# Layer norm, selective state-space scan and sign-weight feed-forward with residual

A Trainium2 kernel in raw Bass for eight cores, and a series of changes to it. Each change is traced through the code, then its result is given.

Each core handles two sequences as eight tiles of 512 tokens, with features on partitions and 16 channel blocks per tile. ACT computes most of the layer norm and the decay factors, POOL the scan inputs, DVE the recurrence in `ps_h` and its weighted sums, and PE the projections, the sign-weight matmuls into `ps_f` and the transposes into `ps_z`. Weights pass through a ring of `NWR` slots in `wr`: the first tile signs and stores them, later tiles reload them from `scr_w`. After the constants are set up, every step is a function placed at a numeric position by `at`, and the sorted positions fix the order in which instructions are issued. Cross-engine order comes from tokens in `tk`, each a semaphore and a count, which `need` turns into a wait when the engine has not already passed that count.

## The reference

~~~python
import numpy as np
import jax
import jax.numpy as jnp
def _softmax(x, axis=-1):
    return jax.nn.softmax(x, axis=axis)
def _gelu(x):
    return jax.nn.gelu(x, approximate=True)
def _silu(x):
    return jax.nn.silu(x)
def _sigmoid(x):
    return jax.nn.sigmoid(x)
def _layernorm(x, axis=-1, eps=1e-5):
    m = jnp.mean(x, axis=axis, keepdims=True)
    v = jnp.var(x, axis=axis, keepdims=True)
    return (x - m) / jnp.sqrt(v + eps)
def _scatter_add(tgt, idx, src, axis=0):
    return tgt.at[idx].add(src)
def _segment_sum(src, seg, n):
    return jax.ops.segment_sum(src, seg, n)
kernel_name = 'mk_prb_d1_jaxref_2048_e792ce'
def setup_inputs(seed: int = 0):
    np.random.seed(seed)
    _w = jnp.asarray
    def _L0_attn_setup():
        import jax, jax.numpy as jnp
        import numpy as np
        BSZ, T, D, N, R = (2, 2048, 2048, 16, 128)
        key = jax.random.key(seed)
        ks = jax.random.split(key, 5)
        x = jax.random.normal(ks[0], (BSZ, T, D), dtype=jnp.float32)
        W_xproj = jax.random.normal(ks[1], (R + 2 * N, D), dtype=jnp.float32) * 0.02
        W_dt = jax.random.normal(ks[2], (D, R), dtype=jnp.float32) * 0.02
        b_dt = jnp.exp(jax.random.uniform(ks[3], (D,), minval=np.log(0.001), maxval=np.log(0.1)).astype(jnp.float32))
        A_log = jax.random.normal(ks[4], (D, N), dtype=jnp.float32) * 0.01
        D_param = jnp.ones((D,), dtype=jnp.float32)
        return {'x': x, 'W_xproj': W_xproj, 'W_dt': W_dt, 'b_dt': b_dt, 'A_log': A_log, 'D_param': D_param}
    _L0_attn_in = _L0_attn_setup()
    def _L0_ffn_setup():
        import jax, jax.numpy as jnp
        import numpy as np
        @jax.custom_vjp
        def ste_sign(x):
            return jnp.sign(x)
        def _ste_fwd(x):
            return (jnp.sign(x), None)
        def _ste_bwd(_, g):
            return (g,)
        ste_sign.defvjp(_ste_fwd, _ste_bwd)
        D_MODEL = 2048
        D_HIDDEN = 8192
        key = jax.random.key(seed)
        k_x, k_up, k_dn = jax.random.split(key, 3)
        x = jax.random.normal(k_x, (2, 2048, D_MODEL), dtype=jnp.float32)
        up_weight = jax.random.normal(k_up, (D_HIDDEN, D_MODEL), dtype=jnp.float32) * 0.02
        down_weight = jax.random.normal(k_dn, (D_MODEL, D_HIDDEN), dtype=jnp.float32) * 0.02
        up_scale = jnp.ones((D_HIDDEN,), dtype=jnp.float32)
        down_scale = jnp.ones((D_MODEL,), dtype=jnp.float32)
        output_scale = jnp.ones((1,), dtype=jnp.float32)
        return {'x': x, 'up_weight': up_weight, 'down_weight': down_weight, 'up_scale': up_scale, 'down_scale': down_scale, 'output_scale': output_scale}
    _L0_ffn_in = _L0_ffn_setup()
    _d = {
        "L0_attn_x": _L0_attn_in["x"],
        "L0_attn_W_xproj": _L0_attn_in["W_xproj"],
        "L0_attn_W_dt": _L0_attn_in["W_dt"],
        "L0_attn_b_dt": _L0_attn_in["b_dt"],
        "L0_attn_A_log": _L0_attn_in["A_log"],
        "L0_attn_D_param": _L0_attn_in["D_param"],
        "L0_ffn_up_weight": _L0_ffn_in["up_weight"],
        "L0_ffn_down_weight": _L0_ffn_in["down_weight"],
        "L0_ffn_up_scale": _L0_ffn_in["up_scale"],
        "L0_ffn_down_scale": _L0_ffn_in["down_scale"],
        "L0_ffn_output_scale": _L0_ffn_in["output_scale"],
    }
    _x0 = _d["L0_attn_x"]
    _d["L0_attn_x"] = jax.random.normal(jax.random.fold_in(jax.random.key(seed), 1), (16, 2048, 2048), dtype=_x0.dtype)
    del _x0
    return _d
def reference(L0_attn_x, L0_attn_W_xproj, L0_attn_W_dt, L0_attn_b_dt, L0_attn_A_log, L0_attn_D_param, L0_ffn_up_weight, L0_ffn_down_weight, L0_ffn_up_scale, L0_ffn_down_scale, L0_ffn_output_scale):
    def _L0_attn_ref(x, W_xproj, W_dt, b_dt, A_log, D_param):
        import jax, jax.numpy as jnp
        import numpy as np
        BSZ, T, D, N, R = (2, 2048, 2048, 16, 128)
        r = W_dt.shape[1]
        n = A_log.shape[1]
        xz = jnp.einsum('btd,rd->btr', x, W_xproj)
        delta_r = xz[..., :r]
        B_mat = xz[..., r:r + n]
        C_mat = xz[..., r + n:]
        delta = jax.nn.softplus(jnp.einsum('btr,dr->btd', delta_r, W_dt) + b_dt)
        A = -jnp.exp(A_log)
        dA = jnp.exp(delta[..., None] * A)
        Bu = delta[..., None] * B_mat[:, :, None, :] * x[..., None]
        def step(h, inp):
            dA_t, Bu_t, C_t = inp
            h = dA_t * h + Bu_t
            y = jnp.sum(h * C_t[:, None, :], axis=-1)
            return (h, y)
        h0 = jnp.zeros((x.shape[0], x.shape[2], n), dtype=Bu.dtype)
        _, ys = jax.lax.scan(step, h0, (dA.swapaxes(0, 1), Bu.swapaxes(0, 1), C_mat.swapaxes(0, 1)))
        y = ys.swapaxes(0, 1)
        return y + x * D_param
    def _L0_ffn_ref(x, up_weight, down_weight, up_scale, down_scale, output_scale):
        import jax, jax.numpy as jnp
        import numpy as np
        @jax.custom_vjp
        def ste_sign(x):
            return jnp.sign(x)
        def _ste_fwd(x):
            return (jnp.sign(x), None)
        def _ste_bwd(_, g):
            return (g,)
        ste_sign.defvjp(_ste_fwd, _ste_bwd)
        D_MODEL = 2048
        D_HIDDEN = 8192
        up_w = ste_sign(up_weight)
        down_w = ste_sign(down_weight)
        hidden = jnp.einsum('bsd,hd->bsh', x, up_w) * up_scale
        hidden = jax.nn.relu(hidden)
        out = jnp.einsum('bsh,dh->bsd', hidden, down_w) * down_scale
        return out * output_scale
    x = L0_attn_x
    xn = _layernorm(x, axis=-1)
    x = x + _L0_attn_ref(xn, L0_attn_W_xproj, L0_attn_W_dt, L0_attn_b_dt, L0_attn_A_log, L0_attn_D_param) + _L0_ffn_ref(xn, L0_ffn_up_weight, L0_ffn_down_weight, L0_ffn_up_scale, L0_ffn_down_scale, L0_ffn_output_scale)
    return x
~~~

## The kernel

This version passes the check below.

~~~python
import numpy as np
import ml_dtypes
from contextlib import ExitStack
import concourse.bass as bass
import concourse.mybir as mybir
from concourse.bass_utils import run_bass_kernel_spmd
F32 = mybir.dt.float32
BF16 = mybir.dt.bfloat16
AF = mybir.ActivationFunctionType
ALU = mybir.AluOpType
AX = mybir.AxisListType
B_CORE = 2
T = 2048
D = 2048
N = 16
HID = 8192
TT = 512
NT = (B_CORE * T) // TT
SEQ = T // TT
NDC = D // 128
NJ = HID // 128
UPT = NJ + 64
STEPS = NT * NDC
NPOS = STEPS * N
NU = NT * UPT
LA = 4
LB = 4
NWR = 3
NLD = 3
P0 = 6
class Sem:
    def __init__(self, stack, nc, name):
        self.h = stack.enter_context(nc.semaphore(name))
        self.name = name
        self.n = 0
def build_nc():
    nc = bass.Bass("TRN2", target_bir_lowering=False)
    def dram(name, shape, dt, kind):
        return nc.dram_tensor(name, shape, dt, kind=kind).ap()
    x_d = dram("x", [B_CORE * T, D], F32, "ExternalInput")
    wx_d = dram("wx", [128, NDC * 160], F32, "ExternalInput")
    wdt_d = dram("wdt", [128, D], F32, "ExternalInput")
    alog_d = dram("alog", [128, NDC * N], F32, "ExternalInput")
    bdt_d = dram("bdt", [128, NDC], F32, "ExternalInput")
    dpar_d = dram("dpar", [128, NDC], F32, "ExternalInput")
    usc_d = dram("usc", [128, NJ], F32, "ExternalInput")
    dsc_d = dram("dsc", [128, NDC], F32, "ExternalInput")
    osc_d = dram("osc", [128, 1], F32, "ExternalInput")
    w_d = dram("w", [UPT, 128, 2048], F32, "ExternalInput")
    idf_d = dram("identf", [128, 128], F32, "ExternalInput")
    idb_d = dram("identb", [128, 128], BF16, "ExternalInput")
    cv_d = dram("cvals", [128, 3], F32, "ExternalInput")
    out_d = dram("out", [B_CORE * T, D], F32, "ExternalOutput")
    scr_w = dram("scr_w", [UPT, 128, 2048], BF16, "Internal")
    scr_x = dram("scr_x", [NT, NDC, 128, TT], BF16, "Internal")
    scr_bc = dram("scr_bc", [NT, 32 * TT], BF16, "Internal")
    scr_z = dram("scr_z", [B_CORE * T, D], F32, "Internal")
    stk = ExitStack()
    def sb(name, shape, dt):
        return stk.enter_context(nc.sbuf_tensor(name, shape, dt))
    def pst(name, shape, dt):
        return stk.enter_context(nc.psum_tensor(name, shape, dt))
    with stk:
        xn = sb("xn", [128, NDC * TT], BF16)
        bct = sb("bct", [128, 32 * TT], BF16)
        hid = sb("hid", [128, NJ * TT], BF16)
        w_t = sb("w_t", [128, 4 * TT], F32)
        acc = sb("acc", [128, 2 * 4 * TT], F32)
        Bu = sb("Bu", [128, LB * TT], F32)
        delta = sb("delta", [128, 2 * TT], F32)
        u_t = sb("u", [128, TT], F32)
        xc = sb("xc", [128, 2 * TT], BF16)
        ld = sb("ld", [128, NLD * 1024], F32)
        xnt = sb("xnt", [128, 2 * 512], BF16)
        dx = sb("dx", [128, TT], F32)
        xz = sb("xz", [128, 2 * TT], F32)
        zf = sb("zf", [128, 2 * TT], F32)
        f_t = sb("f", [128, TT], F32)
        wr = sb("wr", [128, NWR * 2048], BF16)
        wx_sb = sb("wx_sb", [128, NDC * 160], BF16)
        wdt_sb = sb("wdt_sb", [128, D], BF16)
        negA = sb("negA", [128, NDC * N], F32)
        st = sb("st", [128, NDC * N], F32)
        dr = sb("dr", [128, 2 * TT], BF16)
        bc = sb("bc", [32, TT], BF16)
        bdt_sb = sb("bdt_sb", [128, NDC], F32)
        dpar_sb = sb("dpar_sb", [128, NDC], F32)
        usc_sb = sb("usc_sb", [128, NJ], F32)
        dsos = sb("dsos", [128, NDC], F32)
        osc_sb = sb("osc_sb", [128, 1], F32)
        cv_sb = sb("cv_sb", [128, 3], F32)
        idf = sb("idf", [128, 128], F32)
        idb = sb("idb", [128, 128], BF16)
        ln = sb("ln", [128, 64], F32)
        ps_h = pst("ps_h", [128, LA * 512], F32)
        ps_f = pst("ps_f", [128, 2 * 512], F32)
        ps_m = pst("ps_m", [128, 512], F32)
        ps_z = pst("ps_z", [128, 512], F32)
        ps_tr = ps_m[:, 0:256].bitcast(BF16)
        def sem(name):
            return Sem(stk, nc, name)
        s_cst = sem("s_cst")
        s_pe, s_act, s_dve, s_pool = sem("s_pe"), sem("s_act"), sem("s_dve"), sem("s_pool")
        s_ld = [sem(f"s_ld{i}") for i in range(NLD)]
        s_wr = [sem(f"s_wr{i}") for i in range(NWR)]
        s_ws = [sem(f"s_ws{i}") for i in range(NWR)]
        s_xs, s_bs = sem("s_xs"), sem("s_bs")
        s_xc = [sem("s_xc0"), sem("s_xc1")]
        s_bct = [sem(f"s_bct{i}") for i in range(4)]
        s_xz = [sem("s_xz0"), sem("s_xz1")]
        s_zs = [sem("s_zs0"), sem("s_zs1")]
        s_zf = [sem("s_zf0"), sem("s_zf1")]
        s_os = [sem("s_os0"), sem("s_os1")]
        PE, ACT, DVE, POOL, SP = nc.tensor, nc.scalar, nc.vector, nc.gpsimd, nc.sync
        held = {}
        def need(eng, *tokens):
            for t in tokens:
                if t is None:
                    continue
                s, v = t
                key = (id(eng), s.name)
                if held.get(key, 0) < v:
                    eng.wait_ge(s.h, v)
                    held[key] = v
        def done(instr, s, k=1):
            instr.then_inc(s.h, k)
            s.n += k
            return (s, s.n)
        def dma(to, of, s):
            return done(SP.dma_start(to, of), s, 16)
        tk = {}
        def past(name, i):
            return tk[name, i] if i >= 0 else None
        tk["wx0"] = dma(ld[:, 0:2048], wx_d[:, 0:2048], s_cst)
        dma(ld[:, 2048:2560], wx_d[:, 2048:2560], s_cst)
        dma(negA[:, :], alog_d[:, :], s_cst)
        dma(bdt_sb[:, :], bdt_d[:, :], s_cst)
        dma(dpar_sb[:, :], dpar_d[:, :], s_cst)
        dma(usc_sb[:, :], usc_d[:, :], s_cst)
        dma(dsos[:, :], dsc_d[:, :], s_cst)
        dma(osc_sb[:, :], osc_d[:, :], s_cst)
        dma(cv_sb[:, :], cv_d[:, :], s_cst)
        dma(idf[:, :], idf_d[:, :], s_cst)
        tk["cst"] = dma(idb[:, :], idb_d[:, :], s_cst)
        ACT.add_instruction(mybir.InstLoadActFuncSet(
            name=nc.get_next_instruction_name(), act_func_set_id=6, ins=[], outs=[]))
        need(ACT, tk["cst"])
        tk["wx"] = done(ACT.copy(wx_sb[:, :], ld[:, 0:2560]), s_act)
        need(SP, tk["wx"])
        tk["wdt_ld"] = dma(ld[:, 0:2048], wdt_d[:, :], s_cst)
        t = done(ACT.activation(negA[:, :], negA[:, :], AF.Exp), s_act)
        need(ACT, t)
        done(ACT.mul(negA[:, :], negA[:, :], cv_sb[:, 2:3]), s_act)
        done(ACT.mul(dsos[:, :], dsos[:, :], osc_sb[:, 0:1]), s_act)
        need(ACT, tk["wdt_ld"])
        tk["wdt"] = done(ACT.copy(wdt_sb[:, :], ld[:, 0:2048]), s_act)
        need(ACT, tk["wdt"])
        hooks = {}
        def at(pos, fn):
            hooks.setdefault(pos, []).append(fn)
        jobs = []
        def job(pos, src, use):
            jobs.append((pos, len(jobs), src, use))
        def set_jobs():
            jobs.sort()
            for i, (pos, _, src, use) in enumerate(jobs):
                slot = i % NLD
                buf = ld[:, slot * 1024:(slot + 1) * 1024]
                def load(i=i, slot=slot, buf=buf, src=src):
                    need(SP, tk["ld_free", i - NLD] if i >= NLD else tk["wdt"])
                    tk["ld", i] = dma(buf, src, s_ld[slot])
                def run(i=i, buf=buf, use=use):
                    need(ACT, tk["ld", i])
                    tk["ld_free", i] = use(buf)
                if i < NLD:
                    at(-1000, load)
                else:
                    at(jobs[i - NLD][0], load)
                at(pos, run)
        def plan_ln(k, base):
            def stat(ts, hf):
                def use(buf):
                    c = ts * 2 + hf
                    need(ACT, past("ln_free", k - 1), tk.get("junk"))
                    t = done(ACT.activation(xnt[:, 0:1024], buf, AF.Square,
                                            accum_out=ln[:, c:c + 1]), s_act)
                    need(ACT, t)
                    tk["junk"] = done(ACT.activation(xnt[:, 0:1024], buf, AF.Copy,
                                                     accum_out=ln[:, 8 + c:9 + c]), s_act)
                    return tk["junk"]
                return use
            for i in range(8):
                ts, hf = i // 2, i % 2
                row = k * TT + ts * 128
                job(base + 84 + 6 * i, x_d[row:row + 128, hf * 1024:(hf + 1) * 1024],
                    stat(ts, hf))
            def chain0():
                need(POOL, tk["junk"])
                a = ln[:, 0:16].rearrange("p (c h) -> p c h", h=2)
                tk["ln_sum"] = done(POOL.tensor_tensor(ln[:, 16:24], a[:, :, 0], a[:, :, 1],
                                                       ALU.add), s_pool)
            def chain1():
                need(ACT, tk["ln_sum"])
                done(ACT.mul(ln[:, 24:28], ln[:, 20:24], -1.0 / D), s_act)
                t = done(ACT.mul(ln[:, 28:32], ln[:, 16:20], 1.0 / D), s_act)
                need(ACT, t)
                tk["ln_m2"] = done(ACT.activation(ln[:, 32:36], ln[:, 24:28], AF.Square), s_act)
            def chain2():
                need(POOL, tk["ln_m2"])
                tk["ln_var"] = done(POOL.tensor_tensor(ln[:, 36:40], ln[:, 28:32], ln[:, 32:36],
                                                       ALU.subtract), s_pool)
            def chain3():
                need(ACT, tk["ln_var"])
                t = done(ACT.activation(ln[:, 40:44], ln[:, 36:40], AF.Ln,
                                        bias=cv_sb[:, 0:1]), s_act)
                need(ACT, t)
                tk["ln_rstd"] = done(ACT.activation(ln[:, 44:48], ln[:, 40:44], AF.Exp,
                                                    scale=cv_sb[:, 1:2]), s_act)
            def chain4():
                need(POOL, tk["ln_rstd"])
                tk["ln_nmr"] = done(POOL.tensor_tensor(ln[:, 48:52], ln[:, 24:28], ln[:, 44:48],
                                                       ALU.mult), s_pool)
            for i, fn in enumerate((chain0, chain1, chain2, chain3, chain4)):
                at(base + 130 + 2 * i, fn)
            spots = [base + 144 + 16 * a + b for a in range(6) for b in (7, 11, 15)]
            def norm(j, buf):
                ts, hf = j // 2, j % 2
                for e in range(2):
                    i = 2 * j + e
                    need(ACT, tk["ln_nmr"], tk["junk"], past("xT", 16 * k + i - 2))
                    tk["xnt", k, i] = done(ACT.activation(
                        xnt[:, e * 512:(e + 1) * 512], buf[:, e * 512:(e + 1) * 512],
                        AF.Identity, scale=ln[:, 44 + ts:45 + ts],
                        bias=ln[:, 48 + ts:49 + ts]), s_act)
                tk["ln_free", k] = tk["xnt", k, 2 * j + 1]
                return tk["xnt", k, 2 * j + 1]
            for j in range(8):
                ts, hf = j // 2, j % 2
                row = k * TT + ts * 128
                job(spots[2 * j] - 2, x_d[row:row + 128, hf * 1024:(hf + 1) * 1024],
                    lambda buf, j=j: norm(j, buf))
            def trans(i):
                need(PE, tk["xnt", k, i], tk.get("m_free"), tk["cst"])
                e = i % 2
                for b in range(4):
                    ins = PE.transpose(ps_tr[:, b * 128:(b + 1) * 128],
                                       xnt[:, e * 512 + b * 128:e * 512 + (b + 1) * 128],
                                       idb[:, :])
                tk["xT", 16 * k + i] = done(ins, s_pe)
            def evict(i):
                ts, g = i // 4, i % 4
                need(ACT, tk["xT", 16 * k + i], past("mm", (k - 1) * UPT + 63),
                     past("xs", k - 1), past("xz_mm", k - 1))
                to = xn[:, :].rearrange("p (c t) -> p c t", c=NDC)[
                    :, g * 4:(g + 1) * 4, ts * 128:(ts + 1) * 128]
                tk["m_free"] = tk["xT_ev", k] = done(
                    ACT.copy(to, ps_tr[:, 0:512].rearrange("p (a b) -> p a b", a=4)), s_act)
            for i in range(16):
                at(spots[i], lambda i=i: trans(i))
                at(spots[i] + 2, lambda i=i: evict(i))
            def xstore():
                need(SP, tk["xT_ev", k])
                tk["xs", k] = dma(scr_x[k].rearrange("c p t -> p c t"),
                                  xn[:, :].rearrange("p (c t) -> p c t", c=NDC), s_xs)
            def proj(lo, hi, to):
                need(PE, tk["xT_ev", k], tk["wx"], tk.get("m_free"))
                for c in range(NDC):
                    ins = PE.matmul(to, wx_sb[:, c * 160 + lo:c * 160 + hi],
                                    xn[:, c * TT:(c + 1) * TT],
                                    start=(c == 0), stop=(c == NDC - 1))
                tk["xz_mm", k] = done(ins, s_pe)
            def get_dr():
                need(ACT, tk["xz_mm", k], past("dmm", 16 * (k - 1) - 1))
                tk["m_free"] = tk["dr", k] = done(
                    ACT.copy(dr[:, (k % 2) * TT:(k % 2 + 1) * TT], ps_m[:, :]), s_act)
            def get_bc():
                need(ACT, tk["xz_mm", k], past("bs", k - 1))
                tk["m_free"] = tk["bc", k] = done(ACT.copy(bc[:, :], ps_m[0:32, :]), s_act)
            def bstore():
                need(SP, tk["bc", k])
                tk["bs", k] = dma(scr_bc[k].rearrange("(r t) -> r t", r=32), bc[:, :], s_bs)
            p = spots[15]
            at(p + 3, xstore)
            at(p + 3, lambda: proj(128, 160, ps_m[0:32, :]))
            at(p + 5, get_bc)
            at(p + 6, bstore)
            at(p + 7, lambda: proj(0, 128, ps_m[:, :]))
            at(p + 9, get_dr)
        def load_bct(k, i):
            if k > 0:
                last = 16 * (16 * k - 1) + (i % 2) * 8 + 7
                need(SP, tk["Bu", last] if i < 2 else tk["w", last])
            need(SP, tk["bs", k])
            tk["bct", k, i] = dma(bct[:, i * 4096:(i + 1) * 4096],
                                  scr_bc[k, i * 4096:(i + 1) * 4096].partition_broadcast(128),
                                  s_bct[i])
        def load_xc(s):
            k, c = divmod(s, NDC)
            need(SP, tk["xs", k], past("dx", s - 2), past("u", s - 2))
            tk["xc", s] = dma(xc[:, (s % 2) * TT:(s % 2 + 1) * TT], scr_x[k, c], s_xc[s % 2])
        def delta_mm(s):
            k, c = divmod(s, NDC)
            need(PE, tk["dr", k], tk["wdt"], tk.get("m_free"))
            tk["dmm", s] = done(PE.matmul(ps_m[:, :], wdt_sb[:, c * 128:(c + 1) * 128],
                                          dr[:, (k % 2) * TT:(k % 2 + 1) * TT],
                                          start=True, stop=True), s_pe)
        def dslot(s):
            return delta[:, (s % 2) * TT:(s % 2 + 1) * TT]
        def softplus(s):
            c = s % NDC
            need(ACT, tk["dmm", s], past("u", s - 2))
            tk["m_free"] = done(ACT.activation(dslot(s), ps_m[:, :], AF.Exp,
                                               bias=bdt_sb[:, c:c + 1]), s_act)
            need(ACT, tk["m_free"])
            tk["delta", s] = done(ACT.activation(dslot(s), dslot(s), AF.Ln, bias=1.0), s_act)
        def get_u(s):
            need(POOL, tk["delta", s], tk["xc", s], past("Bu", N * s - 1))
            tk["u", s] = done(POOL.tensor_tensor(u_t[:, :], dslot(s),
                                                 xc[:, (s % 2) * TT:(s % 2 + 1) * TT],
                                                 ALU.mult), s_pool)
        def get_dx(s):
            c = s % NDC
            need(ACT, tk["xc", s], past("zT", s - 1))
            tk["dx", s] = done(ACT.activation(dx[:, :], xc[:, (s % 2) * TT:(s % 2 + 1) * TT],
                                              AF.Identity, scale=dpar_sb[:, c:c + 1]), s_act)
        def get_dA(g):
            s, n = divmod(g, N)
            col = (s % NDC) * N + n
            need(ACT, tk["delta", s], past("w", g - LA), past("st", g - LA))
            b = g % LA
            tk["dA", g] = done(ACT.activation(ps_h[:, b * 512:(b + 1) * 512], dslot(s), AF.Exp,
                                              scale=negA[:, col:col + 1]), s_act)
        def get_Bu(g):
            s, n = divmod(g, N)
            k = s // NDC
            need(POOL, tk["u", s], tk["bct", k, n // 8], past("scan", g - LB))
            b = g % LB
            tk["Bu", g] = done(POOL.tensor_tensor(Bu[:, b * TT:(b + 1) * TT], u_t[:, :],
                                                  bct[:, n * TT:(n + 1) * TT], ALU.mult), s_pool)
        def scan(g):
            s, n = divmod(g, N)
            k, c = divmod(s, NDC)
            col = c * N + n
            need(DVE, tk["dA", g], tk["Bu", g])
            first = 0.0
            if k % SEQ:
                need(DVE, tk["st", g - N * NDC])
                first = st[:, col:col + 1]
            a, b = g % LA, g % LB
            h = ps_h[:, a * 512:(a + 1) * 512]
            tk["scan", g] = done(DVE.tensor_tensor_scan(
                h, h, Bu[:, b * TT:(b + 1) * TT], first, ALU.mult, ALU.add), s_dve)
        def carry(g):
            s, n = divmod(g, N)
            k, c = divmod(s, NDC)
            tk["st", g] = tk["st", g - 1] = None
            if k % SEQ != SEQ - 1:
                a = (g - 1) % LA
                need(ACT, tk["w", g])
                tk["st", g] = tk["st", g - 1] = done(ACT.copy(
                    st[:, c * N + n - 1:c * N + n + 1],
                    ps_h[:, a * 512:(a + 2) * 512].rearrange("p (n t) -> p n t", n=2)[
                        :, :, TT - 1]), s_act)
        def after_two(g):
            s, n = divmod(g, N)
            k, c = divmod(s, NDC)
            a = (g - 1) % LA
            ac = acc[:, (s % 2) * 2048:(s % 2 + 1) * 2048]
            to = ac if n < 4 else w_t
            o = (n - 1) % 4 * TT
            need(DVE, tk["scan", g], tk["bct", k, 2 + n // 8],
                 past("zT", s - 2) if n < 4 else tk["acc", s])
            tk["w", g] = tk["w", g - 1] = tk["acc", s] = done(DVE.tensor_tensor(
                to[:, o:o + 2 * TT], ps_h[:, a * 512:(a + 2) * 512],
                bct[:, (15 + n) * TT:(17 + n) * TT], ALU.mult), s_dve)
        def after_four(g):
            s, n = divmod(g, N)
            ac = acc[:, (s % 2) * 2048:(s % 2 + 1) * 2048]
            if n > 4:
                need(DVE, tk["w", g])
                tk["acc", s] = done(DVE.tensor_tensor(ac, ac, w_t[:, :], ALU.add), s_dve)
        def load_xz(s):
            k, c = divmod(s, NDC)
            need(SP, past("zs", s - 2))
            tk["xz", s] = dma(
                xz[:, (s % 2) * TT:(s % 2 + 1) * TT].rearrange("p (b c) -> p b c", b=4),
                x_d[k * TT:(k + 1) * TT, c * 128:(c + 1) * 128].rearrange(
                    "(b p) c -> p b c", p=128), s_xz[s % 2])
        def z_trans(s):
            need(PE, tk["acc", s], tk["dx", s], tk.get("z_free"), tk["cst"])
            ac = acc[:, (s % 2) * 2048:(s % 2 + 1) * 2048]
            src = [dx[:, :]] + [ac[:, i * TT:(i + 1) * TT] for i in range(4)]
            for i, a in enumerate(src):
                for b in range(4):
                    ins = PE.matmul(ps_z[:, b * 128:(b + 1) * 128], a[:, b * 128:(b + 1) * 128],
                                    idf[:, :], start=(i == 0 and b == 0), stop=(i == 4),
                                    is_transpose=True, skip_group_check=True)
            tk["zT", s] = done(ins, s_pe)
        def z_add(s):
            need(DVE, tk["zT", s], tk["xz", s])
            sl = xz[:, (s % 2) * TT:(s % 2 + 1) * TT]
            tk["z_add", s] = tk["z_free"] = done(
                DVE.tensor_tensor(sl, sl, ps_z[:, :], ALU.add), s_dve)
        def z_store(s):
            k, c = divmod(s, NDC)
            need(SP, tk["z_add", s])
            tk["zs", s] = dma(
                scr_z[k * TT:(k + 1) * TT, c * 128:(c + 1) * 128].rearrange(
                    "(b p) c -> p b c", p=128),
                xz[:, (s % 2) * TT:(s % 2 + 1) * TT].rearrange("p (b c) -> p b c", b=4),
                s_zs[s % 2])
        def unit_pos(m):
            return P0 + 2 * m
        def wslot(m):
            return wr[:, (m % NWR) * 2048:(m % NWR + 1) * 2048]
        def sign_half(m, hf):
            def use(buf):
                need(ACT, past("mm", m - NWR), past("ws", m - NWR))
                tk["sg", m, hf] = done(
                    ACT.sign(wslot(m)[:, hf * 1024:(hf + 1) * 1024], buf), s_act)
                return tk["sg", m, hf]
            return use
        def w_store(m):
            need(SP, tk["sg", m, 0], tk["sg", m, 1])
            tk["ws", m] = dma(scr_w[m], wslot(m), s_ws[m % NWR])
        def w_load(m):
            need(SP, tk["mm", m - NWR], tk["ws", m % UPT])
            if m - NWR < UPT:
                need(SP, tk["ws", m - NWR])
            tk["wl", m] = dma(wslot(m), scr_w[m % UPT], s_wr[m % NWR])
        bank = {"n": 0}
        def unit(m):
            k, j = divmod(m, UPT)
            if k == 0:
                need(PE, tk["sg", m, 0], tk["sg", m, 1])
            else:
                need(PE, tk["wl", m])
            W = wslot(m)
            up = j < NJ
            q = (j - NJ) % 4
            if up or q == 0:
                need(PE, past("ps_free", bank["n"] - 2))
                tk["bank", m] = bank["n"] % 2
                tk["use", m] = bank["n"]
                bank["n"] += 1
            else:
                tk["bank", m] = tk["bank", m - 1]
                tk["use", m] = tk["use", m - 1]
            b = tk["bank", m]
            if up:
                need(PE, tk["xT_ev", k])
            else:
                need(PE, tk["relu", k * UPT + 16 * q + 15])
            for i in range(16):
                rhs = xn if up else hid
                o = (i if up else 16 * q + i) * TT
                ins = PE.matmul(ps_f[:, b * 512:(b + 1) * 512], W[:, i * 128:(i + 1) * 128],
                                rhs[:, o:o + TT], start=(i == 0 and (up or q == 0)),
                                stop=(i == 15 and (up or q == 3)))
            tk["mm", m] = done(ins, s_pe)
        def relu(m):
            j = m % UPT
            b = tk["bank", m]
            need(ACT, tk["mm", m])
            tk["relu", m] = tk["ps_free", tk["use", m]] = done(
                ACT.activation(hid[:, j * TT:(j + 1) * TT], ps_f[:, b * 512:(b + 1) * 512],
                               AF.Relu, scale=usc_sb[:, j:j + 1]), s_act)
        def f_get(m, s):
            c = s % NDC
            b = tk["bank", m]
            need(ACT, tk["mm", m], past("fT", s - 1))
            tk["f", s] = tk["ps_free", tk["use", m]] = done(
                ACT.activation(f_t[:, :], ps_f[:, b * 512:(b + 1) * 512], AF.Identity,
                               scale=dsos[:, c:c + 1]), s_act)
        def f_trans(s):
            need(PE, tk["f", s], tk.get("z_free"))
            for b in range(4):
                ins = PE.matmul(ps_z[:, b * 128:(b + 1) * 128], f_t[:, b * 128:(b + 1) * 128],
                                idf[:, :], start=True, stop=True, is_transpose=True)
            tk["fT", s] = done(ins, s_pe)
        def load_zf(s):
            k, c = divmod(s, NDC)
            need(SP, tk["zs", s], past("os", s - 2))
            tk["zf", s] = dma(
                zf[:, (s % 2) * TT:(s % 2 + 1) * TT].rearrange("p (b c) -> p b c", b=4),
                scr_z[k * TT:(k + 1) * TT, c * 128:(c + 1) * 128].rearrange(
                    "(b p) c -> p b c", p=128), s_zf[s % 2])
        def o_add(s):
            need(DVE, tk["fT", s], tk["zf", s])
            sl = zf[:, (s % 2) * TT:(s % 2 + 1) * TT]
            tk["o_add", s] = tk["z_free"] = done(
                DVE.tensor_tensor(sl, sl, ps_z[:, :], ALU.add), s_dve)
        def o_store(s):
            k, c = divmod(s, NDC)
            need(SP, tk["o_add", s])
            tk["os", s] = dma(
                out_d[k * TT:(k + 1) * TT, c * 128:(c + 1) * 128].rearrange(
                    "(b p) c -> p b c", p=128),
                zf[:, (s % 2) * TT:(s % 2 + 1) * TT].rearrange("p (b c) -> p b c", b=4),
                s_os[s % 2])
        for k in range(NT):
            plan_ln(k, 256 * (k - 1))
        for m in range(UPT):
            for hf in range(2):
                job(unit_pos(m) - 1, w_d[m, :, hf * 1024:(hf + 1) * 1024], sign_half(m, hf))
        set_jobs()
        for i in range(4):
            at(-15, lambda i=i: load_bct(0, i))
        for k in range(1, NT):
            e = 256 * k
            at(e - 9 - LB + 0.6, lambda k=k: load_bct(k, 0))
            at(e - 9 + 0.6, lambda k=k: load_bct(k, 2))
            at(e - 1 - LB + 0.6, lambda k=k: load_bct(k, 1))
            at(e - 1 + 0.6, lambda k=k: load_bct(k, 3))
        for s in range(STEPS):
            p = 16 * s
            at(p - 20, lambda s=s: load_xc(s))
            at(p - 14, lambda s=s: delta_mm(s))
            at(p - 11 + 0.5, lambda s=s: softplus(s))
            at(p - LB, lambda s=s: get_u(s))
            at(p + 6.5, lambda s=s: get_dx(s))
            at(p + 10, lambda s=s: load_xz(s))
            at(p + 18, lambda s=s: z_trans(s))
            at(p + 20.5, lambda s=s: z_add(s))
            at(p + 22, lambda s=s: z_store(s))
        for m in range(NU):
            p = unit_pos(m)
            k, j = divmod(m, UPT)
            if k == 0:
                at(p, lambda m=m: w_store(m))
            else:
                at(p - 2 * NWR + 1, lambda m=m: w_load(m))
            at(p, lambda m=m: unit(m))
            if j < NJ:
                at(p + 3.5, lambda m=m: relu(m))
            elif (j - NJ) % 4 == 3:
                s = k * NDC + (j - NJ) // 4
                at(p + 3.5, lambda m=m, s=s: f_get(m, s))
                at(p + 10, lambda s=s: f_trans(s))
                at(p + 7, lambda s=s: load_zf(s))
                at(p + 12.5, lambda s=s: o_add(s))
                at(p + 14, lambda s=s: o_store(s))
        for g in range(NPOS):
            at(g + 0.1, lambda g=g: scan(g))
            at(g - LB + 0.3, lambda g=g: get_Bu(g))
            if g % 2:
                at(g + 0.4, lambda g=g: after_two(g))
                at(g + 0.5, lambda g=g: carry(g))
                at(g - LA + 0.6, lambda g=g: get_dA(g - 1))
                at(g - LA + 0.6, lambda g=g: get_dA(g))
            if g % 4 == 3:
                at(g + 0.5, lambda g=g: after_four(g))
        for p in sorted(hooks):
            for fn in hooks[p]:
                fn()
        for s in s_os:
            SP.wait_ge(s.h, s.n)
    return nc
def _pack_inputs(W_xproj, W_dt, b_dt, A_log, D_param, up_w, dn_w, us, ds, osf):
    f32 = np.float32
    wx = np.ascontiguousarray(
        np.asarray(W_xproj, f32).T.reshape(16, 128, 160)
        .transpose(1, 0, 2).reshape(128, 16 * 160))
    wdt = np.ascontiguousarray(np.asarray(W_dt, f32).T)
    alog = np.ascontiguousarray(
        np.asarray(A_log, f32).reshape(16, 128, 16)
        .transpose(1, 0, 2).reshape(128, 256))
    bdt = np.ascontiguousarray(np.asarray(b_dt, f32).reshape(16, 128).T)
    dpar = np.ascontiguousarray(np.asarray(D_param, f32).reshape(16, 128).T)
    usc = np.ascontiguousarray(np.asarray(us, f32).reshape(64, 128).T)
    dsc = np.ascontiguousarray(np.asarray(ds, f32).reshape(16, 128).T)
    osc = np.ascontiguousarray(
        np.broadcast_to(np.asarray(osf, f32).reshape(1, 1), (128, 1)))
    upw = (np.asarray(up_w, f32).reshape(64, 128, 16, 128)
           .transpose(0, 3, 2, 1).reshape(64, 128, 2048))
    dnw = (np.asarray(dn_w, f32).reshape(16, 128, 4, 16, 128)
           .transpose(0, 2, 4, 3, 1).reshape(64, 128, 2048))
    w = np.ascontiguousarray(np.concatenate([upw, dnw], axis=0))
    identf = np.eye(128, dtype=f32)
    identb = np.eye(128, dtype=ml_dtypes.bfloat16)
    cvals = np.ascontiguousarray(
        np.broadcast_to(np.array([[1e-5, -0.5, -1.0]], f32), (128, 3)))
    return dict(wx=wx, wdt=wdt, alog=alog, bdt=bdt, dpar=dpar, usc=usc,
                dsc=dsc, osc=osc, w=w, identf=identf, identb=identb, cvals=cvals)
def kernel(L0_attn_x, L0_attn_W_xproj, L0_attn_W_dt, L0_attn_b_dt,
           L0_attn_A_log, L0_attn_D_param, L0_ffn_up_weight,
           L0_ffn_down_weight, L0_ffn_up_scale, L0_ffn_down_scale,
           L0_ffn_output_scale):
    shared = _pack_inputs(L0_attn_W_xproj, L0_attn_W_dt, L0_attn_b_dt,
                          L0_attn_A_log, L0_attn_D_param, L0_ffn_up_weight,
                          L0_ffn_down_weight, L0_ffn_up_scale,
                          L0_ffn_down_scale, L0_ffn_output_scale)
    x = np.asarray(L0_attn_x, np.float32)
    nc = build_nc()
    in_maps = []
    for c in range(8):
        im = dict(shared)
        im["x"] = np.ascontiguousarray(x[2 * c:2 * c + 2].reshape(B_CORE * T, D))
        in_maps.append(im)
    res = run_bass_kernel_spmd(nc, in_maps, core_ids=list(range(8)))
    out = np.stack([np.asarray(r["out"], np.float32).reshape(B_CORE, T, D)
                    for r in res.results], axis=0)
    return np.ascontiguousarray(out.reshape(16, T, D))
~~~

## The check

Each version is built for the chip and then run in the instruction-level simulator with its race detector on. The run must end, and the outputs must be finite and agree with the reference within bounds. A version can fail by a data race (a PSUM bank conflict among them), a semaphore race, a deadlock, NaN or inf, wrong values, a read of memory that it has not written, or a refusal by the build. The simulator fills memory that was never written with NaN and refuses most reads of bytes that still belong to an earlier tile.

## Change 1, to the kernel above

~~~diff
--- before.py
+++ after.py
@@ -415,7 +415,7 @@
             return wr[:, (m % NWR) * 2048:(m % NWR + 1) * 2048]
         def sign_half(m, hf):
             def use(buf):
-                need(ACT, past("mm", m - NWR), past("ws", m - NWR))
+                need(ACT, tk.get(("mm", m - NWR)), tk.get(("ws", m - NWR)))
                 tk["sg", m, hf] = done(
                     ACT.sign(wslot(m)[:, hf * 1024:(hf + 1) * 1024], buf), s_act)
                 return tk["sg", m, hf]
@@ -424,9 +424,7 @@
             need(SP, tk["sg", m, 0], tk["sg", m, 1])
             tk["ws", m] = dma(scr_w[m], wslot(m), s_ws[m % NWR])
         def w_load(m):
-            need(SP, tk["mm", m - NWR], tk["ws", m % UPT])
-            if m - NWR < UPT:
-                need(SP, tk["ws", m - NWR])
+            need(SP, tk["mm", m - NWR], tk.get(("ws", m - NWR)), tk["ws", m % UPT])
             tk["wl", m] = dma(wslot(m), scr_w[m % UPT], s_wr[m % NWR])
         bank = {"n": 0}
         def unit(m):
@@ -439,7 +437,7 @@
             up = j < NJ
             q = (j - NJ) % 4
             if up or q == 0:
-                need(PE, past("ps_free", bank["n"] - 2))
+                need(PE, tk.get(("ps_free", bank["n"] - 2)))
                 tk["bank", m] = bank["n"] % 2
                 tk["use", m] = bank["n"]
                 bank["n"] += 1
~~~

The change replaces `past(...)` lookups with `tk.get(...)` in `sign_half` and `unit`, and folds the guarded `ws` wait of `w_load` into one call with `tk.get(...)`. Two things are to be checked: whether every `mm` and `ws` token that guards reuse of a `wr` slot is recorded when it is looked up, and whether `unit` still waits for the `ps_free` token of the `ps_f` bank it overwrites.

`sign_half(m)` runs for m from 0 to 127 at `unit_pos(m) - 1`, which is 2m + 5. `unit(m - 3)` and `w_store(m - 3)` run at 2m and record `mm` and `ws` there. `w_load(m)` runs at `p - 2 * NWR + 1`, which is 2m + 1, again behind position 2m. `ws` keys exist only for 0 to 127. `w_load(128)` to `w_load(130)` therefore find `ws` of 125 to 127; from 131 on a load filled the slot, no store reads it, and `get` returns None, which `need` skips. Negative indices have no key either. Every matmul and store that reads a `wr` slot is waited for before the slot is rewritten.

`unit` takes bank `bank["n"] % 2`, so use n - 2 is the bank's previous holder. Where that holder is an up unit, its `relu` recorded the token at p - 0.5, or at p - 6.5 for a tile's second down group. A later down group, or a later tile's first up unit, finds an `f_get` at p - 6.5, and a later tile's second up unit finds the last `f_get` at p - 0.5. From use 2 on the key is present, so the same waits are issued.

Verdict: it passes the check.

Result: the version passed the check.

## Change 2, on top of change 1

~~~diff
--- before.py
+++ after.py
@@ -399,8 +399,7 @@
         def z_add(s):
             need(DVE, tk["zT", s], tk["xz", s])
             sl = xz[:, (s % 2) * TT:(s % 2 + 1) * TT]
-            tk["z_add", s] = tk["z_free"] = done(
-                DVE.tensor_tensor(sl, sl, ps_z[:, :], ALU.add), s_dve)
+            tk["z_add", s] = done(DVE.tensor_tensor(sl, sl, ps_z[:, :], ALU.add), s_dve)
         def z_store(s):
             k, c = divmod(s, NDC)
             need(SP, tk["z_add", s])
~~~

The change makes `z_add` record only `z_add`, so that `z_free` is set by `o_add` alone. Two things are to be checked: whether `z_trans` writes `ps_z` only after the preceding `z_add` has read it, by way of its `acc` wait, and whether `f_trans` writes `ps_z` only after the preceding `z_add` has read it.

`z_trans(s)` runs at 16s + 18 and waits for `tk["acc", s]`, last set by `after_four` at 16s + 15.5. `z_add(s - 1)` runs at 16s + 4.5, ahead of that on DVE, and both count on `s_dve`. DVE's queue is strict FIFO, so the `acc` count includes the read of `ps_z` by `z_add(s - 1)`. This place holds.

`f_trans(0)` belongs to unit 67, whose `unit_pos` is 140, so it runs at 150. Ahead of it `z_trans(8)` fills `ps_z` at 146 and `z_add(8)` reads it at 148.5. `f_trans(0)` waits for `tk["f", 0]`, an ACT token from 143.5, and for `tk.get("z_free")`, which is None because the first `o_add` runs at 152.5.

PE's newest indirect word of DVE comes from `unit(71)` at 148: it waits for signs that ACT issued at 147, after `carry` had waited for `w` of 145. `z_add(8)` is five DVE instructions later. PE can overwrite `ps_z` while DVE reads it, a race on the data and on the bank.

Verdict: it fails with a data race.

Result: the version failed with a data race.

~~~text
PsumBankConflict: PSUM bank conflict (core 0): PE WRITE(ps_z) and the earlier DVE READ(ps_z) both use PSUM bank 7, partitions 0-31, and nothing orders them: the earlier instruction is DVE instruction #259 and engine PE is only synchronized with DVE instructions through #254. Two engines may not access one 2048-byte PSUM bank within the same 32-partition quadrant at the same time, reads included and whether or not their bytes overlap (here partitions 0-127 on DVE and 0-127 on PE): the bank is one single-ported RAM per partition and the hardware does not arbitrate. On trn2 the NEFF runs to completion and NRT reports TRAINIUM_NC_ERROR_TYPE_PSUM_COLLISION (NRT_EXEC_COMPLETED_WITH_ERR, code 1004), a colliding read can return corrupted data and a colliding Activation or DVE write is mostly dropped; measured for every pairing of a PE write, an Activation read or write and a DVE read or write in one block, clean across quadrants and across banks. Order the two with a semaphore wait, or put them on different banks. (neuron-cc's scheduler fences such pairs, in a pass concourse does not run; Tile serializes the accesses to each PSUM bank.)
[cut]
~~~

## Change 3, to the kernel above

~~~diff
--- before.py
+++ after.py
@@ -6,6 +6,7 @@
 from concourse.bass_utils import run_bass_kernel_spmd
 F32 = mybir.dt.float32
 BF16 = mybir.dt.bfloat16
+FP8 = mybir.dt.float8e4
 AF = mybir.ActivationFunctionType
 ALU = mybir.AluOpType
 AX = mybir.AxisListType
@@ -25,9 +26,11 @@
 NU = NT * UPT
 LA = 4
 LB = 4
-NWR = 3
+NWR = 4
 NLD = 3
-P0 = 6
+P0 = -12
+GAP0 = 2.7
+GAP = (NPOS + 12 - P0 - UPT * GAP0) / (NU - UPT)
 class Sem:
     def __init__(self, stack, nc, name):
         self.h = stack.enter_context(nc.semaphore(name))
~~~

The change raises `NWR` to 4, moves `P0` to -12, and defines `FP8`, `GAP0` and `GAP`, which nothing else uses, while `unit_pos` keeps its step of 2. Two things are to be checked: whether the larger `wr` fits in SBUF beside the other tensors, and whether each token, such as `zs` in `load_zf`, is recorded before the hook that reads it runs.

The tensors from `xn` to `f_t` take 182,272 bytes per partition, among them 65,536 for `hid` and 32,768 for `bct`. `wr` now takes 4 × 2,048 × 2 = 16,384. `wx_sb`, `wdt_sb`, `negA`, `st` and `dr` add 13,312, which makes 211,968. The SBUF page of the Trainium skill leaves about 208 KiB, 212,992 bytes, beside the DMA scratch. `bc` has only 32 partitions, yet its 1,024 bytes are reserved on all 128. With it the sum equals that whole figure, while `bdt_sb` to `ln` still ask for 1,488. The space ends at `bc`, and the 214,480 bytes do not fit.

`load_zf` runs at `p + 7`. With `P0` at -12, block c of tile 0 has p = 122 + 8c, so the hook sits at 129 + 8c, while `z_store` records `zs` at 16c + 22. For c = 14 that is 241 against 246, so `tk["zs", s]` would be a missing key. This second fault is not reached: all tensors are allocated before the loop over `sorted(hooks)` begins.

Verdict: the build refuses it.

Result: the version was refused by the build.

~~~text
AssertionError: ran out of SBUF while allocating tensor bc (dt.bfloat16[32, 512]); need 1024B, have 864B (base=228480, top=229344)
  line 597, in kernel: nc = build_nc()
  line 88, in build_nc: bc = sb("bc", [32, TT], BF16)
  line 63, in sb: return stk.enter_context(nc.sbuf_tensor(name, shape, dt))
~~~

## Change 4, to the kernel above

~~~diff
--- before.py
+++ after.py
@@ -356,7 +356,7 @@
             tk["st", g] = tk["st", g - 1] = None
             if k % SEQ != SEQ - 1:
                 a = (g - 1) % LA
-                need(ACT, tk["w", g])
+                need(ACT, tk["scan", g])
                 tk["st", g] = tk["st", g - 1] = done(ACT.copy(
                     st[:, c * N + n - 1:c * N + n + 1],
                     ps_h[:, a * 512:(a + 2) * 512].rearrange("p (n t) -> p n t", n=2)[
@@ -544,8 +544,8 @@
             at(g + 0.1, lambda g=g: scan(g))
             at(g - LB + 0.3, lambda g=g: get_Bu(g))
             if g % 2:
+                at(g + 0.2, lambda g=g: carry(g))
                 at(g + 0.4, lambda g=g: after_two(g))
-                at(g + 0.5, lambda g=g: carry(g))
                 at(g - LA + 0.6, lambda g=g: get_dA(g - 1))
                 at(g - LA + 0.6, lambda g=g: get_dA(g))
             if g % 4 == 3:
~~~

The change issues `carry` before `after_two` and makes its copy into `st` wait for the `scan` token instead of the `w` token. Two things are to be checked: whether the `scan` token of `g` covers both `ps_h` columns copied and earlier reads of the `st` columns overwritten, and whether ACT's read in `carry` and DVE's read in `after_two` of the same `ps_h` banks need no mutual ordering.

`scan(g - 1)` and `scan(g)` are both DVE instructions counted on `s_dve`, and DVE's queue is strict FIFO. Waiting for `tk["scan", g]` therefore covers both last columns that `carry(g)` copies. The two `st` columns it overwrites are read only as `first` by scans of the same two columns, this pair being the newest. The first place holds.

At g = 1, k is 0, so `carry` copies, with `a = 0`. At 1.2 ACT waits for `scan` 1 and reads the banks of `ps_h[:, a * 512:(a + 2) * 512]`, the first two. At 1.4 `after_two(1)` on DVE waits for `scan` 1 and `bct` (there is no `zT` of s - 2 yet), then reads all 1,024 columns of the same banks. DVE's newest wait on ACT is `dA` 1, made by `scan(1)`; ACT issues `dA` 2 and `dA` 3 after that, and only then the copy.

Both reads are released by one scan, and neither waits for the other. The PSUM page of the Trainium skill states that two engines on one bank and quadrant collide, two reads included, and that colliding reads return wrong data.

Verdict: it fails with a data race.

Result: the version failed with a data race.

~~~text
PsumBankConflict: PSUM bank conflict (core 0): DVE READ(ps_h) and the earlier Activation READ(ps_h) both use PSUM bank 0, partitions 0-31, and nothing orders them: the earlier instruction is Activation instruction #67 and engine DVE is only synchronized with Activation instructions through #64. Two engines may not access one 2048-byte PSUM bank within the same 32-partition quadrant at the same time, reads included and whether or not their bytes overlap (here partitions 0-127 on Activation and 0-127 on DVE): the bank is one single-ported RAM per partition and the hardware does not arbitrate. On trn2 the NEFF runs to completion and NRT reports TRAINIUM_NC_ERROR_TYPE_PSUM_COLLISION (NRT_EXEC_COMPLETED_WITH_ERR, code 1004), a colliding read can return corrupted data and a colliding Activation or DVE write is mostly dropped; measured for every pairing of a PE write, an Activation read or write and a DVE read or write in one block, clean across quadrants and across banks. Order the two with a semaphore wait, or put them on different banks. (neuron-cc's scheduler fences such pairs, in a pass concourse does not run; Tile serializes the accesses to each PSUM bank.)
[cut]
~~~

## Change 5, to the kernel above

~~~diff
--- before.py
+++ after.py
@@ -181,7 +181,7 @@
             def stat(ts, hf):
                 def use(buf):
                     c = ts * 2 + hf
-                    need(ACT, past("ln_free", k - 1), tk.get("junk"))
+                    need(ACT, tk.get(("ln_free", k - 1)), tk.get("junk"))
                     t = done(ACT.activation(xnt[:, 0:1024], buf, AF.Square,
                                             accum_out=ln[:, c:c + 1]), s_act)
                     need(ACT, t)
@@ -227,7 +227,8 @@
                 ts, hf = j // 2, j % 2
                 for e in range(2):
                     i = 2 * j + e
-                    need(ACT, tk["ln_nmr"], tk["junk"], past("xT", 16 * k + i - 2))
+                    need(ACT, tk["ln_nmr"], tk["junk"], tk.get(("xT", k, i - 2)),
+                         tk.get(("xT", k - 1, 14 + i)))
                     tk["xnt", k, i] = done(ACT.activation(
                         xnt[:, e * 512:(e + 1) * 512], buf[:, e * 512:(e + 1) * 512],
                         AF.Identity, scale=ln[:, 44 + ts:45 + ts],
@@ -246,11 +247,11 @@
                     ins = PE.transpose(ps_tr[:, b * 128:(b + 1) * 128],
                                        xnt[:, e * 512 + b * 128:e * 512 + (b + 1) * 128],
                                        idb[:, :])
-                tk["xT", 16 * k + i] = done(ins, s_pe)
+                tk["xT", k, i] = done(ins, s_pe)
             def evict(i):
                 ts, g = i // 4, i % 4
-                need(ACT, tk["xT", 16 * k + i], past("mm", (k - 1) * UPT + 63),
-                     past("xs", k - 1), past("xz_mm", k - 1))
+                need(ACT, tk["xT", k, i], tk.get(("up", (k - 1) * UPT + 63)),
+                     tk.get(("xs", k - 1)), tk.get(("xz_mm", k - 1)))
                 to = xn[:, :].rearrange("p (c t) -> p c t", c=NDC)[
                     :, g * 4:(g + 1) * 4, ts * 128:(ts + 1) * 128]
                 tk["m_free"] = tk["xT_ev", k] = done(
@@ -270,7 +271,7 @@
                                     start=(c == 0), stop=(c == NDC - 1))
                 tk["xz_mm", k] = done(ins, s_pe)
             def get_dr():
-                need(ACT, tk["xz_mm", k], past("dmm", 16 * (k - 1) - 1))
+                need(ACT, tk["xz_mm", k], tk.get(("dmm", 16 * (k - 1) - 1)))
                 tk["m_free"] = tk["dr", k] = done(
                     ACT.copy(dr[:, (k % 2) * TT:(k % 2 + 1) * TT], ps_m[:, :]), s_act)
             def get_bc():
~~~

The change rekeys `xT` tokens by tile and index, replaces several `past` lookups with `tk.get`, and has `evict` look up `up` instead of `mm`. Two things are to be checked: whether the two `xT` lookups in `norm` name the transpose that last read each `xnt` half, and whether `evict` overwrites `xn` only after the previous tile's last up-projection matmul has read it.

`norm` writes half `e` of `xnt` for i = 2j + e, and `trans(i)` reads half `i % 2`, so the last reader is the transpose two indices back. For i of 2 or more `("xT", k, i - 2)` names it, and index 14 + i is at least 16, which has no key. For i of 0 or 1 the first key is absent and `("xT", k - 1, 14 + i)` names transpose 14 or 15 of the previous tile. `norm(j)` runs at `spots[2 * j] - 2`; neighbouring spots are 4 or 8 apart, so `trans(2j - 1)` has recorded its token.

`unit` records `mm`, and no line records `up`, so that lookup in `evict` gives None. Unit (k - 1)·128 + 63 runs at 256(k - 1) + 132. `trans(0)` of tile k runs at 256(k - 1) + 151, also on PE and counted on `s_pe`. `evict(0)` waits for its larger count, and PE matmuls, transposes included, complete in program order. `relu` on ACT had also waited for that unit's `mm` at 256(k - 1) + 135.5. The up-projection reads of `xn` are finished before `evict` overwrites it.

Verdict: it passes the check.

Result: the version passed the check.
